# A change to a kernel

A Trainium2 kernel in raw Bass. Each change is traced through the code before it is run; then its result is given, and at the end why.

## The inputs

The reference program's inputs, by name, type and shape:

~~~text
L0_attn_a_x: float32 [8, 512, 256]
L0_attn_a_Wq: float32 [256, 256]
L0_attn_a_bq: float32 [256]
L0_attn_a_Wk: float32 [256, 256]
L0_attn_a_bk: float32 [256]
L0_attn_a_Wv: float32 [256, 256]
L0_attn_a_bv: float32 [256]
L0_attn_a_Wo: float32 [256, 256]
L0_attn_a_bo: float32 [256]
L0_attn_b_scale1: float32 [256]
L0_attn_b_scale2: float32 [256]
L0_attn_b_wq: float32 [256, 256]
L0_attn_b_wk: float32 [256, 256]
L0_attn_b_wv: float32 [256, 256]
L0_attn_b_wg1: float32 [16, 256]
L0_attn_b_bg1: float32 [16]
L0_attn_b_wg2: float32 [256, 16]
L0_attn_b_bg2: float32 [256]
L0_attn_b_wog: float32 [256, 256]
L0_attn_b_bog: float32 [256]
L0_attn_b_wo: float32 [256, 256]
L0_attn_b_w_gate: float32 [1024, 256]
L0_attn_b_w_up: float32 [1024, 256]
L0_attn_b_w_down: float32 [256, 1024]
L0_ffn_router_w: float32 [16, 256]
L0_ffn_router_b: float32 [16]
L0_ffn_w1: float32 [1024, 256]
L0_ffn_b1: float32 [1024]
L0_ffn_w2: float32 [256, 1024]
L0_ffn_b2: float32 [256]
~~~

## The kernel

This version passes the check below. Parts that the changes do not touch are left out, as marked.

~~~python
from contextlib import ExitStack
import concourse.bass as bass
from concourse import mybir
ALU = mybir.AluOpType
ACT = mybir.ActivationFunctionType
AX_X = mybir.AxisListType.X
F32 = mybir.dt.float32
F32R = mybir.dt.float32r
BF16 = mybir.dt.bfloat16
P = 128
B, L, D = 8, 512, 256
H, DH = 16, 16
NC = D // P
NT = L // P
HU = P // DH
NPAIR = HU // 2
NMS = NPAIR * NT
HG = 4
# ... lines 19 to 27 left out
PASSES = ((0, 0), (0, 1), (1, 0))
QUAD = 32
BELOW_OUTPUTS = 1360
O_ROWS = (HG - 1) * QUAD + OR
# ... lines 32 to 38 left out
NE, TOPK = 16, 4
# ... lines 40 to 44 left out
GATE_TEMP = 16.0
# ... lines 46 to 64 left out
class Link:
    def __init__(self, eng, sem, const):
        self.eng, self.sem, self.const, self.base, self.n = eng, sem, const, 0, 0
    def __call__(self, ins, alone=False):
        ins.then_inc(self.sem, 1)
# ... lines 70 to 80 left out
def split_home(nc, sb, name, shape):
    with ExitStack() as own:
        raw = own.enter_context(nc.sbuf_tensor(f"{name}_raw", shape, F32))
    lo = sb(f"{name}_lo", shape, F32R)
    return (sb(f"{name}_hi", shape, F32R), lo), raw
def attention(nc, ctx, dram, sb, ps, sem, const):
    stays = lambda name, shape, dt: ctx.enter_context(nc.sbuf_tensor(name, shape, dt))
    w1, w1_raw = split_home(nc, stays, "w1", [P, NC, HID])
    w2, w2_raw = split_home(nc, stays, "w2", [P, NM, D])
    w_r = stays("w_r", [P, NC, 2 * NE], F32R)
    expand = stays("expand", [P, HID], BF16)
    rb_all, b2_all = stays("rb_all", [P, NE], F32), stays("b2_all", [P, D], F32)
    rw_raw = stays("rw_raw", [P, NC, NE], F32)
    ffn_pieces = [(dram["w1"][c * P:(c + 1) * P, :], [t[:, c, :] for t in w1], w1_raw[:, c, :])
                  for c in range(NC)]
    for k in range(2):
        part = slice(k * NM // 2, (k + 1) * NM // 2)
        ffn_pieces.append((dram["w2"][k * NM // 2 * P:(k + 1) * NM // 2 * P, :].rearrange("(m p) n -> p m n", p=P),
                           [t[:, part, :] for t in w2], w2_raw[:, part, :]))
    ffn_pieces.append((dram["rw"].rearrange("(c p) n -> p c n", p=P), [w_r[:, :, 0:NE], w_r[:, :, NE:2 * NE]], rw_raw[:, :, :]))
# ... lines 101 to 111 left out
    w_q = [sb(f"wq_a{i}", [P, NC, D], F32R) for i in range(2)]
    w_k = [sb(f"wk_a{i}", [P, NC, D], F32R) for i in range(2)]
    w_v = sb("wv_a", [P, NC, D], F32)
    x_in = sb("x_in", [P, NT, D], F32)
    xn = sb("xn", [P, NT, D], F32)
# ... lines 117 to 136 left out
    bv_all = sb("bv_all", [P, D], F32)
# ... lines 138 to 141 left out
    oa = sb("oa", [P, B * NT, D], F32)
    selT = sb("selT", [P, NT, P], F32)
    w_o = [sb(f"wo_a{i}", [P, NC, D], F32R) for i in range(2)]
    bo_all = sb("bo_all", [P, D], F32)
# ... lines 146 to 148 left out
    bank = [ps[:, k, :] for k in range(8)]
    o_bank, misc = bank[6], bank[7]
# ... lines 151 to 170 left out
    def number(u, b, g, kind, left_out=()):
        count = lambda names: sum(t not in left_out for t in names)
        names = lambda u, g: [t for t, _, _ in tasks_of(u, g)]
# ... lines 174 to 178 left out
        both = [count(names(u, g)) for u, g in ((2, 0), (1, 1))]
# ... lines 180 to 190 left out
    def stack_one(eng, which, par, j, done):
        hi, lo = qk_hi[par][which], qk_lo[par][which]
        for r, src in enumerate(((hi, hi, lo), (hi, lo, hi))[which]):
            for e in range(2):
                eng.dma_start((q_st, k_st)[which][par][64 * e + DH * r:64 * e + DH * r + DH, j, :].bitcast(F32),
                              src[(2 * j + e) * DH:(2 * j + e + 1) * DH, :].bitcast(F32)).then_inc(done[par][j], 16)
    def sp(eng):
        ld = lambda out, in_, s: eng.dma_start(out, in_).then_inc(s, 16)
        ld(x_in[:, :, :], dram["x"][0].rearrange("(t p) c -> p t c", p=P), x_loaded)
        for n, name in enumerate(("Wq", "Wk", "Wo")):
            ld(stage[n], dram[name].rearrange("(c p) n -> p c n", p=P), stage_in[n])
        ld(w_v[:, :, :], dram["Wv"].rearrange("(c p) n -> p c n", p=P), w_in)
        ld(bv_all[:, :], dram["bv"].partition_broadcast(P), w_in)
        ld(bo_all[:, :], dram["bo"].partition_broadcast(P), w_in)
        for src, _, raw in ffn_pieces:
            ld(raw, src, ffn_raw)
        for out, in_ in ((rb_all[:, :], dram["rb"].rearrange("n o -> (o n)").partition_broadcast(P)),
                         (b2_all[:, :], dram["b2"].partition_broadcast(P))):
            ld(out, in_, ffn_small)
        def m_rows(w, par):
            eng.wait_ge(m_ready, w + 1)
            for r in range(2):
                at = 3 * DH + r
                ld(q_st[par][at:at + 65:64, :, :].bitcast(F32), m_rows_sb[HU * r:HU * (r + 1), :], m_in)
            ld(dram["spars"][bass.ds(w * HU, HU), :].rearrange("(j e) l -> e j l", e=2),
               m_rows_sb[2 * HU:3 * HU, :], max_out)
        def last_rows(w, par):
            eng.wait_ge(m_ready, w + 1)
            for r in range(2):
                at = 3 * DH + r
                ld(q_st[par][at:at + 65:64, :, :].bitcast(F32), m_rows_sb[HU * r:HU * (r + 1), :], m_in)
            for e in range(2):
                at = 2 * HU + e * NPAIR
                ld(maxes[w * HU + e:(w + 1) * HU:2, :], m_rows_sb[at:at + NPAIR, :], sp_in)
        def mean_row(w, par):
            eng.wait_ge(mean_ready, w + 1)
            ld(means_dram[bass.ds(w * HU, HU), :], mean_sb[par][:, :], mean_out[par])
# ... lines 228 to 239 left out
        def unit(u, b, g):
# ... lines 241 to 245 left out
            if is_last(u, 2) and not is_last(u, 1):
                eng.wait_ge(max_out, 16 * (2 * B - 1))
                ld(maxes[0:(2 * B - 1) * HU, :], dram["spars"][0:(2 * B - 1) * HU, :], sp_in)
                for par in range(2):
                    eng.wait_ge(mean_out[par], 16 * B)
                ld(means[:, :], means_dram[:, :], sp_in)
# ... lines 252 to 265 left out
    def pool(eng):
# ... lines 267 to 274 left out
        def normalise(n, x_no, load):
# ... lines 276 to 278 left out
            if x_no is not None:
# ... lines 280 to 302 left out
        def ffn_low(n):
            _, ws, raw = ffn_pieces[n]
            eng.wait_ge(ffn_hi, n + 1)
            g_.tensor_tensor(ws[1], raw, ws[0].bitcast(F32), ALU.subtract).then_inc(ffn_lo, 1)
        def spread(n):
# ... lines 308 to 310 left out
            base, pattern, mult = ((0, [[1, HID]], -HID // NE), (HID // NE - 1, [[-1, HID]], HID // NE))[n - 1]
# ... lines 312 to 314 left out
        def bias_rows(n):
            row = lambda k: b1_rest[QUAD * k:QUAD * k + 1, :]
            if n == 0:
                with nc.allow_non_contiguous_dma(reason="4 KB once"):
                    g_.dma_start(row(1).rearrange("q (m p) -> q m p", p=P),
                                 dram["b1"].rearrange("p m -> m p").unsqueeze(0)).then_inc(b1_in, 16)
# ... lines 321 to 324 left out
        def bias_part(n):
            eng.wait_ge(b1_copied, 32)
            row = slice(QUAD * (n + 1), QUAD * (n + 1) + 1)
            eng.wait_ge(expand_made, (3, 4, 7)[n])
            for k in range(n):
# ... lines 330 to 332 left out
                g_.tensor_tensor(b1_rest[row, :], b1_rest[row, :], b1_part[row, :],
                                 ALU.subtract).then_inc(expand_made, 1)
# ... lines 335 to 358 left out
    def dve(eng):
        v = nc.vector
        link = Link(eng, dve_link, const)
# ... lines 362 to 375 left out
        def x_low(c, n):
            eng.wait_ge(x_hi_ready, n)
            v.tensor_tensor(xT_lo[:, c, :], misc[:, :], xT_hi[:, c, :].bitcast(F32),
                            ALU.subtract).then_inc(misc_free, 1)
        def low(which, w, par, freed):
            g = par
            bias = (bq, bk)[which]
            eng.wait_ge(hi_ready, 2 * w + which + 1)
            last = v.scalar_tensor_tensor(qk_lo[par][which][:, :], misc[:, :], bias[:, g:g + 1],
                                          qk_hi[par][which][:, :].bitcast(F32), ALU.add, ALU.subtract)
# ... lines 386 to 393 left out
            v.tensor_tensor(kmean_w[1][:, 0:HU], kmean[:, :], kmean_w[0][:, 0:HU].bitcast(F32),
                            ALU.subtract).then_inc(kmean_ready, 1)
        def values(g, no):
            eng.wait_ge(task_done, no + 1)
            v.tensor_tensor(vz[g][:, :, :, 0:DH],
                            misc[:, :].rearrange("p (t h d) -> p t h d", t=NT, d=DH),
                            bv_all[:, g * P:(g + 1) * P].rearrange("p (h d) -> p h d", d=DH).unsqueeze(
                                1).to_broadcast([P, NT, HU, DH]), ALU.add).then_inc(misc_free, 1)
        def score_max(n, odd, par, h):
# ... lines 403 to 405 left out
            v.tensor_reduce(mc[par][:, qt, 2 * HU + j:MC:NPAIR], ps[:, at:at + 2, :], AX_X,
                            ALU.max).then_inc(max_done, 1)
        def minus_max(n, par):
            eng.wait_ge(max_done, n + 1)
            hi, lo, top = (mc[par][:, :, HU * r:HU * (r + 1)] for r in range(3))
            link(v.tensor_scalar(hi.bitcast(F32R), top, -1.0, None, ALU.mult))
            v.scalar_tensor_tensor(lo.bitcast(F32R), top, -1.0, hi, ALU.mult, ALU.subtract).then_inc(mc_ready, 1)
        def outputs(b, g, gr, no):
            eng.wait_ge(task_done, no + 1)
            src = misc[:, :].rearrange("p (t h c) -> p t h c", t=NT, h=HG)
            link(v.reciprocal(rden[:, :, :], src[:, :, :, DH]))
            at = g * P + gr * HG * DH
            out = oa[:, bass.ts(b, NT), at:at + HG * DH].rearrange("p t (h d) -> p t h d", h=HG)
            v.tensor_tensor(out, src[:, :, :, 0:DH],
                            rden[:, :, :].unsqueeze(3).to_broadcast([P, NT, HG, DH]),
                            ALU.mult).then_inc(misc_free, 1)
        def split_weight(n, w, scale):
            eng.wait_ge(stage_in[n], 16)
            link(v.tensor_scalar(w[0][:, :, :], stage[n], scale, None, ALU.mult))
            return v.scalar_tensor_tensor(w[1][:, :, :], stage[n], scale, w[0][:, :, :].bitcast(F32),
                                          ALU.mult, ALU.subtract)
# ... lines 427 to 469 left out
        def next_max(u, b, g, k):
            at = slot(u, b, g, k)
            if at is None:
                return
            _, par, h = at
# ... lines 475 to 489 left out
        def choose(rounds):
            if not rounds:
                return
            if rounds[0] == 0:
                eng.wait_ge(sp_in, 64)
                link(v.tensor_tensor(race[:, PADS:], means[:, ::-1], maxes[:, ::-1], ALU.subtract))
            for _ in rounds:
# ... lines 497 to 523 left out
        v.tensor_copy(selT[:, :, :], bank[0][:, :].rearrange("p (t r) -> p t r", t=NT)).then_inc(selT_ready, 1)
        return link
    def act(eng):
# ... lines 527 to 533 left out
        def high(which, par, no):
            bias = (bq, bk)[which]
            eng.wait_ge(task_done, no + 1)
            a.activation(qk_hi[par][which][:, :], misc[:, :], ACT.Identity,
                         bias=bias[:, par:par + 1]).then_inc(hi_ready, 1)
# ... lines 539 to 552 left out
        def exps(u, p, half):
# ... lines 554 to 557 left out
            a.activation(pT[p % 2][half][:, :, :], ps[:, 4:6, :], ACT.Exp).then_inc(exp_done, 1)
# ... lines 559 to 594 left out
        for p in range(NGR):
# ... lines 596 to 598 left out
            if p < len(ffn_pieces):
                _, ws, raw = ffn_pieces[p]
                a.activation(ws[0], raw, ACT.Copy).then_inc(ffn_hi, 1)
# ... lines 602 to 610 left out
    def pe(eng):
        t_ = nc.tensor
        def x_task(c):
            for t in range(NT):
                last = t_.transpose(misc[:, t * P:(t + 1) * P], xn[:, t, c * P:(c + 1) * P], ident[:, :])
            return last
        def qk_task(which, g):
            w = (w_q, w_k)[which]
            n = 0
            for c in range(NC):
                for i, k in PASSES:
                    last = t_.matmul(misc[:, :], w[i][:, c, g * P:(g + 1) * P], xT_parts[k][:, c, :],
                                     start=n == 0, stop=n == NC * len(PASSES) - 1)
                    n += 1
            return last
        def v_task(g):
            for t in range(NT):
                for c in range(NC):
                    last = t_.matmul(misc[:, t * P:(t + 1) * P], xT[:, c, t * P:(t + 1) * P],
                                     w_v[:, c, g * P:(g + 1) * P], start=c == 0, stop=c == NC - 1)
            return last
        def mean_task(par):
            for n, (i, k) in enumerate(PASSES):
                last = t_.matmul(misc[:, :], kmean_w[i][:, :], (qk_hi, qk_lo)[k][par][0][:, :],
                                 start=n == 0, stop=n == len(PASSES) - 1)
            return last
        def mx_task(par):
            for t in range(NT):
                last = t_.transpose(misc[0:MC, t * P:(t + 1) * P], mc[par][:, t, :], ident[:, :])
            return last
        def o_task(gr):
            n = O_ROWS
            for t in range(NT):
                last = t_.transpose(misc[:, t * P:t * P + n], oT[gr][0:n, t * P:(t + 1) * P],
                                    ident[0:n, 0:n])
            return last
        def scores(n, odd, par, w_b, h):
# ... lines 648 to 653 left out
            for e in range(2):
                last = t_.matmul(bank[2 * odd + e][:, :],
# ... lines 656 to 658 left out
        def scores_T(u, par, p, half):
# ... lines 660 to 665 left out
            for e in range(2):
                last = t_.matmul(bank[4 + e][:, :], k_st[par][64 * e:64 * e + 64, j, kt * P:(kt + 1) * P],
                                 q_st[par][64 * e:64 * e + 64, j, :], start=True, stop=True)
            last.then_inc(sT_done, 1)
        def products(u, g, p):
# ... lines 671 to 675 left out
            for q in range(HG):
                at = QUAD * q
                last = t_.matmul(o_bank[at:at + OR, :], vz[g][:, kt, HG * gr + q, :],
# ... lines 679 to 713 left out
        def task(u, b, g, t):
            names = [k for k, _, _ in tasks_of(u, g)]
# ... lines 716 to 746 left out
        def next_scores(u, b, g, k):
            at = slot(u, b, g, k)
            if at is None:
# ... lines 750 to 781 left out
        for t in range(NT):
            last = t_.transpose(bank[0][:, t * P:(t + 1) * P], sel[:, t * P:(t + 1) * P], ident[:, :])
        last.then_inc(selT_done, 1)
    return locals()
def project(nc, dram, sb, ps, sem, const, A):
# ... lines 787 to 800 left out
def group(n):
    lt, half = divmod(n, 2)
    return lt, half, slice(half * (B // 2) * NT + lt, (half + 1) * (B // 2) * NT, NT)
# ... lines 804 to 808 left out
def merged(a, b, places):
    out, n = [], 0
    for k, name in enumerate(a):
        while n < len(b) and places[n] <= k:
            out.append(b[n])
            n += 1
        out.append(name)
# ... lines 816 to 824 left out
for _n in range(NGROUP):
    _s = _n % 2
    _other = chain(1 - _s) if _n + 1 < NGROUP else Z_START
    for _name in merged(hidden(_s), _other, FILL if _n + 1 < NGROUP else [9, 11, 15, 16]):
        BEFORE.append((_name, 0 if _name[0] == "z" else (_n + 1) // 2 if _name in _other else _n // 2))
        if _name == f"f{_s}.m1" and _n == NGROUP - 2:
            BEFORE.append(("pads", 0))
# ... lines 832 to 842 left out
def block_part(nc, dram, sb, ps, sem, const):
# ... lines 844 to 846 left out
    w1, w2, w_r, expand = given["w1"], given["w2"], given["w_r"], given["expand"]
    rb_all, b2_all = given["rb_all"], given["b2_all"]
    def two(name, shape):
        return [sb(f"{name}{i}", shape, F32R) for i in range(2)]
    x = [sb(f"x{s}", [P, NT, D], F32) for s in range(2)]
    tok = [sb(f"tok{s}", [P, NT, D], F32) for s in range(2)]
    xT = [two(f"xT_b{s}", [P, NC, L]) for s in range(2)]
    w = sb("w", [P, NC, L], F32)
    hf = [[w[:, 0, :]], [sb(f"hf1{k}", [P, L], F32) for k in range(2)]]
    with ExitStack() as own:
        og = own.enter_context(nc.sbuf_tensor("og", [P, NT, D], F32))
    h = [[[sb(f"h{s}{k}{a}", [P, L], F32R) for a in range(2)] for k in range(2)] for s in range(2)]
    maskT = [sb(f"maskT{s}", [P, L], BF16) for s in range(2)]
    lg = [sb(f"lg{s}", [P, NT, TOPK + NE], F32) for s in range(2)]
    lg_out = [sb(f"lg_out{s}", [P, NT, TOPK + NE], F32) for s in range(2)]
    top8 = [sb(f"top8_b{s}", [P, NT, 8], F32) for s in range(2)]
    lmax = [sb(f"lmax{s}", [P, NT], F32) for s in range(2)]
    mask = [sb(f"mask{s}", [P, NT, NE], F32) for s in range(2)]
    stat = [sb(f"stat_b{s}", [P, NT, 6], F32) for s in range(2)]
    mv = [sb(f"mv_b{s}", [P, NT, 2], F32) for s in range(2)]
# ... lines 867 to 873 stand in the diff
    head_sum = sb("head_sum", [P, P], F32)
    W = {n: split_home(nc, sb, f"{n}_b", [P, NC, HID] if n != "w_down" else [P, NM, D])
         for n in ("w_gate", "w_up", "w_down")}
    W |= {n: split_home(nc, sb, f"{n}_b", [P, NC, D]) for n in ("wk", "wq", "wv", "wog")}
    y = sb("y", [P, NT, D], F32)
    qT, kT, vT = (sb(n, [P, NC, L], F32) for n in ("qT", "kT", "vT"))
# ... lines 880 to 890 stand in the diff
        return {k: sem(f"{name}_{k}") for k in kinds}
    T = [site(f"turn{s}", "src", "tr", "hi", "lo") for s in range(2)]
    proj = [site(f"proj{s}", "biased", "wo", "x2") for s in range(2)]
    ffn_kinds = ("var", "rstd", "biased", "rt", "mk", "mt", "mtb", "up", "relu", "hl", "dm")
    F = [site("ffn0", *ffn_kinds), site("ffn1", *ffn_kinds)]
    Z = site("z", "var", "rstd", "rn", "ghs", "out", "cv", "og", "ogb", "ogs")
    R = site("rec", "kd", "pr", "hs", "w")
    O = site("o", "os", "ot", "sq", "var", "rs", "wo", "y")
    G = site("g", "ss", "rn", "xy", "gate", "silu", "up", "pd", "hh", "hl", "dm")
    f1_out = sem("f1_out")
    def turn(k, second):
        return 2 * k + second
    def z_turn(i, second):
        return turn(i + FIRST, second)
    ACC = [0, 4]
    RING = [2, 6]
    SUMS = [ACC[0], RING[0]]
    x1_in = [sem(f"b_x1_in{s}") for s in range(2)]
    x2_out = [sem(f"b_x2_out{s}") for s in range(2)]
    x_in, x_out = sem("b_x_in"), sem("b_x_out")
    pads_cleared, late_hi, late_lo = sem("b_pads_cleared"), sem("b_late_hi"), sem("b_late_lo")
    small_in, b_init = sem("b_small_in"), sem("b_init")
    dve_link = sem("b_dve_link")
    late = []
    def whole(name):
        (hi, lo), raw = W[name]
        late.append((dram[name].rearrange("(c p) n -> p c n", p=P), hi[:, :, :], lo[:, :, :], raw[:, :, :]))
    for name in ("wk", "wq", "wv", "wog"):
        whole(name)
    for name in ("w_gate", "w_up"):
        (hi, lo), raw = W[name]
        for c in range(NC):
            late.append((dram[name][c * P:(c + 1) * P, :], hi[:, c, :], lo[:, c, :], raw[:, c, :]))
    for k in range(2):
        part = slice(k * NM // 2, (k + 1) * NM // 2)
        late.append((dram["w_down"][k * NM // 2 * P:(k + 1) * NM // 2 * P, :].rearrange("(m p) n -> p m n", p=P),
# ... lines 927 to 940 stand in the diff
    def weights_pool(eng):
        eng.wait_ge(*const["units_done"])
    def sp(eng):
        def ld(out, in_, s):
            eng.dma_start(out, in_).then_inc(s, 16)
        def load_group(n):
            ld(x[n % 2][:, :, :], dram["x_tiles"][:, group(n)[2], :], x1_in[n % 2])
        def load(i):
            for e in range(2):
                ld(x[0][e * PB:(e + 1) * PB, :, :], dram["x1_blocks"][e, bass.ts(i, PB), :, :], x_in)
        def store(j):
            eng.wait_ge(f1_out, j + 1)
            for e in range(2):
                ld(dram["out_blocks"][e, bass.ts(j, PB), :, :], tok[0][e * PB:(e + 1) * PB, :, :], x_out)
        load_group(0)
        load_group(1)
        for out, in_ in small:
            ld(out, in_, small_in)
        for src, _, _, raw in late[:NLATE]:
            ld(raw, src, late_raw)
        for n in range(NGROUP):
            s, k = n % 2, n // 2
            eng.wait_ge(proj[s]["x2"], k + 1)
            ld(dram["x1_tiles"][:, group(n)[2], :], x[s][:, :, :], x2_out[s])
            if n + 2 < NGROUP:
                eng.wait_ge(x2_out[s], 16 * (k + 1))
# ... lines 967 to 974 stand in the diff
        eng.wait_ge(x2_out[1], 16 * FIRST)
        with eng.Fori(1, NBLK) as i:
            eng.wait_ge(G["xy"], i)
            load(i)
            store(i - 1)
        store(NBLK - 1)
        eng.wait_ge(x_out, 32 * (NBLK + 1))
    def run(eng, parts, link=None, per=0):
        z_names = set(Z_STREAM)
        at = lambda name, j: j + FIRST if name[0] == "f" else j
        for name, k in BEFORE:
            if name in parts:
                parts[name](k)
        with eng.Fori(1, NBLK) as i:
            if link:
                link.enter(i - 1, per)
            for name in MERGED:
                if name in parts:
                    parts[name](i if name in z_names else at(name, i - 1))
            if link:
# ... lines 995 to 998 left out
    def pool(eng):
        g = nc.gpsimd
        def power(src, dst, half, wait, done, i):
            eng.wait_ge(wait, i + 1)
            g.tensor_tensor(dst, src, half, ALU.pow).then_inc(done, 1)
        def std(s, S, i):
            power(ve[s][:, :], rstd[s][:, :], minus_half[:, 0:NT], S["var"], S["rstd"], i)
        def late_low(n):
            _, hi, lo, raw = late[n]
            if n == CENTRED:
                eng.wait_ge(*late_in(n))
                heads = raw.rearrange("p c (h d) -> p c h d", d=DH)
                total = v_mean[:, :, :].rearrange("p c (h d) -> p c h d", d=1)
                g.tensor_tensor(total, heads[:, :, :, 0:1], heads[:, :, :, 1:2], ALU.add).then_inc(centred, 1)
                for d in range(2, DH):
                    eng.wait_ge(centred, d - 1)
                    g.tensor_tensor(total, total, heads[:, :, :, d:d + 1], ALU.add).then_inc(centred, 1)
                eng.wait_ge(centred, DH - 1)
                g.tensor_scalar(v_mean[:, :, :], v_mean[:, :, :], 1.0 / DH, None, ALU.mult).then_inc(centred, 1)
                eng.wait_ge(centred, DH)
                for c in range(NC):
                    g.tensor_tensor(heads[:, c, :, :], heads[:, c, :, :],
# ... lines 1021 to 1034 stand in the diff
                            ALU.add).then_inc(proj[s]["biased"], 1)
        def ffn_ln(i, s):
            std(s, F[s], i)
            eng.wait_ge(T[s]["src"], turn(i, 1) + 1)
            g.tensor_tensor(x[s][:, :, :], x[s][:, :, :], b2_all[:, :].unsqueeze(1).to_broadcast([P, NT, D]),
                            ALU.add).then_inc(F[s]["biased"], 1)
        def head_sums(i):
            hs3 = head_sum[:, :].rearrange("p (h d) -> p h d", h=HU)
            g.memset(head_sum[:, :], 1.0).then_inc(b_init, 1)
            for n, (base, pattern, mult) in enumerate(((0, [[-DH, HU], [0, DH]], 1),
                                                       (DH - 1, [[DH, HU], [0, DH]], -1))):
                eng.wait_ge(b_init, n + 1)
                g.affine_select(out=hs3, in_=hs3, compare_op=ALU.is_ge, fill=0.0, base=base, pattern=pattern,
                                channel_multiplier=mult).then_inc(b_init, 1)
        def rec(i, t):
            if t == 1:
                eng.wait_ge(Z["cv"], NOUT * (i + 1))
            eng.wait_ge(R["pr"], T8 * i + t)
            keys = kT[:, :, 0:PB * t].rearrange("p c (s n) -> p c s n", s=t)
            decay = aT[:, :, PB * t:PB * (t + 1)].unsqueeze(2).to_broadcast([P, NC, t, PB])
            g.tensor_tensor(keys, keys, decay, ALU.mult).then_inc(R["kd"], 1)
        def z_stats(i):
            std(0, Z, i)
            g.tensor_tensor(root[:, :], mv[0][:, :, 1], plus_half[:, 0:NT], ALU.pow).then_inc(Z["rn"], 1)
# ... lines 1059 to 1066 left out
        def low_h(i, s, m, S, done):
            eng.wait_ge(S[done], NM * i + m + 1)
            hi, lo = h[s][m % 2]
            g.tensor_tensor(lo[:, :], hf[s][m % 2][:, :], hi[:, :].bitcast(F32), ALU.subtract).then_inc(S["hl"], 1)
        parts = {"pads": pads, "z.ready": head_sums, "z.ln": z_stats,
                 "o.rms": out_rms, "o.x": hand_over}
        for n in range(len(late)):
            parts[f"wt{n}"] = lambda i, n=n: late_low(n)
        for t in range(T8 - 1):
            parts[f"rec{t}"] = lambda i, t=t: rec(i, t + 1)
        for s in range(2):
            parts[f"p{s}.x"] = lambda k, s=s: bias(k, s)
            parts[f"f{s}.ln"] = lambda i, s=s: ffn_ln(i, s)
        for m in range(NM):
            parts[f"g.u{m}"] = lambda j, m=m: low_h(j, 1, m, G, "hh")
        run(eng, parts)
    def dve(eng):
        v = nc.vector
        link = Link(eng, dve_link, const)
        def init(i):
            for s in range(2):
                link(v.memset(maskT[s][:, :], 0.0))
                for n in range(3):
                    v.memset(maskT[s][QUAD * (n + 1):QUAD * (n + 1) + 1, :], 1.0)
                last = v.memset(lg[s][:, :, 0:TOPK], BIG)
# ... lines 1092 to 1100 stand in the diff
            lt, half, tiles = group(2 * k + s)
            heads = slice(half * (B // 2) * H, (half + 1) * (B // 2) * H)
            v.tensor_tensor(tok[s][:, :, :].rearrange("p t (h d) -> p t h d", h=H),
                            oa[:, tiles, :].rearrange("p t (h d) -> p t h d", h=H),
                            selT[:, lt, heads].rearrange("p (t h) -> p t h", h=H).unsqueeze(3).to_broadcast(
                                [P, NT, H, DH]), ALU.mult).then_inc(T[s]["src"], 1)
        def add_projected(k, s):
            eng.wait_ge(proj[s]["biased"], k + 1)
            for c in range(2):
                eng.wait_ge(proj[s]["wo"], 2 * k + c + 1)
                rows = x[s][:, 2 * c:2 * c + 2, :]
                last = v.tensor_tensor(rows, ps[:, ACC[s] + c, :].rearrange("p (t c) -> p t c", t=2), rows, ALU.add)
            link(last)
        def layer_norm(i, s, out, S):
            for t in range(NT):
                last = v.bn_stats(stat[s][:, t, :], x[s][:, t, :])
            link(last, alone=True)
            for t in range(NT):
                last = v.bn_aggr(mv[s][:, t, :], stat[s][:, t, :])
            link(last)
            v.tensor_scalar(ve[s][:, :], mv[s][:, :, 1], LN_EPS, None, ALU.add).then_inc(S["var"], 1)
            eng.wait_ge(S["rstd"], i + 1)
            for t in range(NT):
                last = v.tensor_scalar(out[:, t, :], x[s][:, t, :], mv[s][:, t, 0:1], rstd[s][:, t:t + 1],
                                       ALU.subtract, ALU.mult)
            return last
        def z_ln(i):
            eng.wait_ge(x_in, 32 * (i + 1))
            layer_norm(i, 0, y, Z)
# ... lines 1130 to 1135 left out
        def z_rms(i):
            if not isinstance(i, int):
                eng.wait_ge(x_out, 32 * i)
            eng.wait_ge(Z["rn"], i + 1)
            link(v.tensor_tensor(rinv[:, :], root[:, :], rstd[0][:, :], ALU.mult))
            rms_scaled(tok[0], rinv[:, :]).then_inc(T[0]["src"], 1)
        def low(n, s, scale=None):
            for c in range(NC):
                eng.wait_ge(T[s]["hi"], NC * n + c + 1)
                v.scalar_tensor_tensor(xT[s][1][:, c, :], ps[:, RING[s] + c, :],
                                       1.0 if scale is None else scale[:, c:c + 1],
                                       xT[s][0][:, c, :].bitcast(F32), ALU.mult, ALU.subtract).then_inc(T[s]["lo"], 1)
        def add_down(i, s, S, out=None):
            out = out or x[s]
            eng.wait_ge(S["dm"], NM * (i + 1))
            for k in range(2):
                rows = x[s][:, 2 * k:2 * k + 2, :]
                last = v.tensor_tensor(out[:, 2 * k:2 * k + 2, :],
                                       ps[:, ACC[s] + k, :].rearrange("p (t c) -> p t c", t=2), rows, ALU.add)
            return last
        def choose(i, s):
            S = F[s]
            eng.wait_ge(S["rt"], i + 1)
            out = ps[:, RING[s] + 1, 0:NT * 2 * NE].rearrange("p (t e) -> p t e", t=NT)
            logits = lg_out[s][:, :, TOPK:]
            link(v.tensor_tensor(logits, out[:, :, NE:], rb_all[:, :].unsqueeze(1).to_broadcast([P, NT, NE]), ALU.add))
            link(v.tensor_tensor(logits, out[:, :, 0:NE], logits, ALU.add))
            link(v.tensor_reduce(lmax[s][:, :], logits, AX_X, ALU.max))
            link(v.tensor_tensor(lg[s][:, :, TOPK:], logits, lmax[s][:, :].unsqueeze(2).to_broadcast([P, NT, NE]),
                                 ALU.subtract))
            link(v.tensor_scalar(lg[s][:, :, TOPK:], lg[s][:, :, TOPK:], UNDER, None, ALU.max), alone=True)
            for t in range(NT):
                last = v.max(top8[s][:, t, :], lg[s][:, t, :])
            link(last, alone=True)
            for t in range(NT):
                last = v.match_replace(lg_out[s][:, t, :], top8[s][:, t, :], lg[s][:, t, :], GONE)
            link(last)
            v.tensor_scalar(mask[s][:, :, :], lg_out[s][:, :, TOPK:], GONE, 1.0, ALU.is_equal,
                            ALU.subtract).then_inc(S["mk"], 1)
        def group_end(k, s):
            eng.wait_ge(F[s]["biased"], k + 1)
            add_down(k, s, F[s]).then_inc(proj[s]["x2"], 1)
        def g_end(j):
            eng.wait_ge(G["xy"], j + 1)
            link(add_down(j, 1, G))
        def f1_end(k):
            if isinstance(k, int) and k < FIRST:
                return group_end(k, 1)
            j = k - FIRST
            eng.wait_ge(F[1]["biased"], k + 1)
            if isinstance(j, int):
                eng.wait_ge(x_out, 32 * (j + 1))
# ... lines 1188 to 1196 stand in the diff
            if t >= 2:
                eng.wait_ge(R["hs"], T8 * i + t - 1)
            v.tensor_tensor(pr[t % 2][:, :, 0:PB * (t + 1)].rearrange("p c (s n) -> p c s n", n=PB),
                            kT[:, :, 0:PB * (t + 1)].rearrange("p c (s n) -> p c s n", n=PB),
                            qT[:, :, PB * t:PB * (t + 1)].unsqueeze(2).to_broadcast([P, NC, t + 1, PB]),
                            ALU.mult).then_inc(R["pr"], 1)
        def rec(i, t):
            if t == 0:
                eng.wait_ge(Z["cv"], NOUT * i + 7)
                product(i, 0)
            if t + 1 < T8:
                product(i, t + 1)
            n = PB * (t + 1)
            eng.wait_ge(R["hs"], T8 * i + t + 1)
            at = SUMS[t % 2]
            out = oT[:, :, PB * t:n]
            if t == 0:
                v.tensor_tensor(out, ps[:, at:at + NC, 0:n], vT[:, :, 0:n], ALU.mult).then_inc(R["w"], 1)
                return
            v.tensor_tensor(w[:, :, 0:n], ps[:, at:at + NC, 0:n], vT[:, :, 0:n], ALU.mult).then_inc(R["w"], 1)
# ... lines 1217 to 1222 left out
        def og_out(i):
            for k in range(2):
                eng.wait_ge(Z["og"], 2 * i + k + 1)
                last = v.tensor_tensor(og[:, 2 * k:2 * k + 2, :],
                                       ps[:, ACC[0] + k, :].rearrange("p (t c) -> p t c", t=2),
                                       bog_all[:, :].unsqueeze(1).to_broadcast([P, 2, D]), ALU.add)
            last.then_inc(Z["ogb"], 1)
        tokh = tok[0][:, :, :].rearrange("p t (h d) -> p (t h) d", d=DH)
        def o_ln(i):
            eng.wait_ge(Z["ogs"], i + 1)
            for k in range(2):
                eng.wait_ge(O["sq"], 2 * i + k + 1)
                last = v.tensor_tensor(tok[0][:, 2 * k:2 * k + 2, :],
                                       ps[:, RING[0] + k, :].rearrange("p (t c) -> p t c", t=2),
# ... lines 1237 to 1245 left out
            v.tensor_tensor(tokh, tokh, rs[:, :].unsqueeze(2).to_broadcast([P, NT * H, DH]),
                            ALU.mult).then_inc(T[0]["src"], 1)
        def o_add(i):
            for k in range(2):
                eng.wait_ge(O["wo"], 2 * i + k + 1)
                rows = y[:, 2 * k:2 * k + 2, :]
                v.tensor_tensor(rows, ps[:, ACC[0] + k, :].rearrange("p (t c) -> p t c", t=2), rows,
                                ALU.add).then_inc(O["y"], 1)
        def o_rms(i):
# ... lines 1255 to 1257 left out
            rms_scaled(tok[1], rstd[0][:, :]).then_inc(T[1]["src"], 1)
        def hidden_low(i, s, m):
            eng.wait_ge(F[s]["relu"], NM * i + m + 1)
            hi, lo = h[s][m % 2]
            v.scalar_tensor_tensor(lo[:, :], ps[:, RING[s] + m % 2, :], 0.0, hi[:, :].bitcast(F32), ALU.max,
                                   ALU.subtract).then_inc(F[s]["hl"], 1)
        def gated(j, m):
            eng.wait_ge(G["silu"], NM * j + m + 1)
            eng.wait_ge(G["up"], NM * j + m + 1)
            buf = hf[1][m % 2][:, :]
            v.tensor_tensor(buf, ps[:, RING[1] + 1, :], buf, ALU.mult).then_inc(G["pd"], 1)
# ... lines 1269 to 1272 left out
        parts = {"init": init, "z.ready": z_ready, "z.ln": z_ln, "z.rms": z_rms, "z.T": lambda i: low(z_turn(i, 0), 0, s1),
                 "z.o0": gate_in, "og": og_out, "o.ln": o_ln, "o.T": lambda i: low(z_turn(i, 1), 0),
                 "o.wo": o_add, "o.rms": o_rms, "g.T": lambda j: low(z_turn(j, 0), 1, s2), "g.end": g_end,
                 "f0.end": lambda k: group_end(k, 0), "f1.end": f1_end}
        for s in range(2):
# ... lines 1278 to 1280 left out
            parts[f"f{s}.ln"] = lambda k, s=s: layer_norm(k, s, tok[s], F[s]).then_inc(T[s]["src"], 1)
# ... lines 1282 to 1290 left out
    def act(eng):
        a = nc.scalar
        def high(n, s, scale=None):
            for c in range(NC):
                eng.wait_ge(T[s]["tr"], NC * n + c + 1)
                out, src = xT[s][0][:, c, :], ps[:, RING[s] + c, :]
                if scale is None:
                    a.activation(out, src, ACT.Copy).then_inc(T[s]["hi"], 1)
                else:
                    a.activation(out, src, ACT.Identity, scale=scale[:, c:c + 1]).then_inc(T[s]["hi"], 1)
        def late_high(n):
            _, hi, _, raw = late[n]
            eng.wait_ge(*late_in(n))
            if n == CENTRED:
                eng.wait_ge(centred, DH + NC)
            a.activation(hi, raw, ACT.Copy).then_inc(late_hi, 1)
        def mask_out(i, s):
            eng.wait_ge(F[s]["mt"], i + 1)
            a.activation(maskT[s][0:NE, :], ps[0:NE, RING[s] + 1, :], ACT.Copy).then_inc(F[s]["mtb"], 1)
        def relu(i, s, m):
            eng.wait_ge(F[s]["up"], NM * i + m + 1)
            if m >= 2:
                eng.wait_ge(F[s]["dm"], NM * i + m - 1)
            a.activation(h[s][m % 2][0][:, :], ps[:, RING[s] + m % 2, :], ACT.Relu).then_inc(F[s]["relu"], 1)
        def projection(i, n):
# ... lines 1316 to 1322 stand in the diff
            else:
                ins = a.activation(aT[:, n - 7, :], src, ACT.Sigmoid, bias=bg2[:, n - 7:n - 6], scale=1.0 / GATE_TEMP)
            ins.then_inc(Z["cv"], 1)
        def og_silu(i):
            eng.wait_ge(Z["ogb"], i + 1)
            a.activation(og[:, :, :], og[:, :, :], ACT.Silu).then_inc(Z["ogs"], 1)
        def silu(j, m):
            eng.wait_ge(G["gate"], NM * j + m + 1)
            if m >= 2:
                eng.wait_ge(G["hl"], NM * j + m - 1)
            a.activation(hf[1][m % 2][:, :], ps[:, RING[1], :], ACT.Silu).then_inc(G["silu"], 1)
        def o_squares(i):
            for k in range(2):
                eng.wait_ge(O["ot"], 2 * i + k + 1)
                a.activation(sq_rows[:, 2 * k:2 * k + 2, :],
                             ps[:, RING[0] + k, :].rearrange("p (t c) -> p t c", t=2), ACT.Square).then_inc(O["sq"], 1)
        def y_squares(i):
            for k in range(2):
                eng.wait_ge(O["y"], 2 * i + k + 1)
                for t in (2 * k, 2 * k + 1):
                    last = a.activation(sq_rows[:, t, :], y[:, t, :], ACT.Square, scale=float(D) ** -0.5,
# ... lines 1344 to 1348 left out
        parts = {"z.ready": lambda i: eng.wait_ge(small_in, 16 * len(small)),
                 "z.T": lambda i: high(z_turn(i, 0), 0, s1), "og": og_silu, "o.mean": o_squares, "o.ln": deviation,
                 "o.wo": y_squares,
                 "o.T": lambda i: high(z_turn(i, 1), 0), "g.T": lambda j: high(z_turn(j, 0), 1, s2)}
        for n in range(len(late)):
# ... lines 1354 to 1366 left out
    def pe(eng):
        t_ = nc.tensor
        def transposed(n, s):
            eng.wait_ge(T[s]["src"], n + 1)
            for c in range(NC):
                for t in range(NT):
                    last = t_.transpose(ps[:, RING[s] + c, t * P:(t + 1) * P], tok[s][:, t, c * P:(c + 1) * P],
# ... lines 1374 to 1379 left out
        def channels(bank, ws, m, s, close=True):
            n = 0
            for c in range(NC):
                for a, k in PASSES:
                    last = t_.matmul(ps[:, bank, :], ws[a][:, c, m * P:(m + 1) * P], xT[s][k][:, c, :],
                                     start=n == 0, stop=close and n == NC * len(PASSES) - 1)
                    n += 1
            return last
        def rows(ws, s, done):
            for t in range(NT):
                n = 0
                for c in range(NC):
                    for a, k in PASSES:
                        last = t_.matmul(ps[:, ACC[s] + t // 2, (t % 2) * D:(t % 2 + 1) * D],
                                         xT[s][a][:, c, t * P:(t + 1) * P], ws[k][:, c, :],
                                         start=n == 0, stop=n == NC * len(PASSES) - 1)
# ... lines 1396 to 1398 left out
        def projected(k, s):
            eng.wait_ge(T[s]["lo"], NC * (turn(k, 0) + 1))
            rows(w_oa, s, proj[s]["wo"])
        def down(i, s, m, ws, S):
            eng.wait_ge(S["hl"], NM * i + m + 1)
            for t in range(NT):
                for n, (a, k) in enumerate(PASSES):
                    last = t_.matmul(ps[:, ACC[s] + t // 2, (t % 2) * D:(t % 2 + 1) * D],
                                     h[s][m % 2][a][:, t * P:(t + 1) * P], ws[k][:, m, :],
                                     start=m == 0 and n == 0 and t % 2 == 0,
                                     stop=m == NM - 1 and n == len(PASSES) - 1, skip_group_check=True)
            last.then_inc(S["dm"], 1)
        def router(i, s):
            eng.wait_ge(T[s]["lo"], NC * (turn(i, 1) + 1))
            for t in range(NT):
                at = 2 * NE * t
                for n in range(2 * NC):
                    c, k = divmod(n, 2)
                    last = t_.matmul(ps[:, RING[s] + 1, at:at + (NE if k else 2 * NE)],
                                     xT[s][k][:, c, t * P:(t + 1) * P], w_r[:, c, 0:NE if k else 2 * NE],
                                     start=n == 0, stop=n == 2 * NC - 1, skip_group_check=True)
            last.then_inc(F[s]["rt"], 1)
        def masks(i, s):
            eng.wait_ge(F[s]["mk"], i + 1)
            for t in range(NT):
                last = t_.transpose(ps[0:NE, RING[s] + 1, t * P:(t + 1) * P], mask[s][:, t, :], ident[:, :])
            last.then_inc(F[s]["mt"], 1)
        def ffn(i, s, m):
            if m == 1:
                eng.wait_ge(F[s]["mtb"], i + 1)
            if m >= 2:
                eng.wait_ge(F[s]["hl"], NM * i + m - 1)
            bank = RING[s] + m % 2
            if m:
                channels(bank, w1, m, s, close=False)
            else:
                eng.wait_ge(F[s]["mtb"], i + 1)
            t_.matmul(ps[:, bank, :], expand[:, m * P:(m + 1) * P], maskT[s][:, :],
                      start=False, stop=True).then_inc(F[s]["up"], 1)
        outs = [(w_g1, 0)] + [(ws, c) for c in range(NC) for ws in (w_k, w_q, w_v)]
        def projection(i, n):
            if n == 0:
                eng.wait_ge(T[0]["lo"], NC * (z_turn(i, 0) + 1))
            else:
                if n >= 2:
                    eng.wait_ge(Z["cv"], NOUT * i + n - 1)
            bank = RING[0] + n % 2
            if n < len(outs):
                channels(bank, *outs[n], 0).then_inc(Z["out"], 1)
# ... lines 1448 to 1457 stand in the diff
        def rec(i, t):
            eng.wait_ge(R["pr"], T8 * i + t + 1)
            if t == 0:
                eng.wait_ge(Z["ogb"], i + 1)
            if t == 1:
                eng.wait_ge(Z["cv"], NOUT * (i + 1))
            if t >= 2:
                eng.wait_ge(R["w"], T8 * i + t - 1)
            for c in range(NC):
                last = t_.matmul(ps[:, SUMS[t % 2] + c, 0:PB * (t + 1)], head_sum[:, :],
                                 pr[t % 2][:, c, 0:PB * (t + 1)], start=True, stop=True)
            last.then_inc(R["hs"], 1)
        def o_back(i):
            eng.wait_ge(O["os"], i + 1)
            for t in range(NT):
                for c in range(NC):
                    at = (t % 2) * D + c * P
                    last = t_.transpose(ps[:, RING[0] + t // 2, at:at + P], oT[:, c, t * P:(t + 1) * P], ident[:, :])
                if t % 2:
                    last.then_inc(O["ot"], 1)
        def o_wo(i):
            eng.wait_ge(T[0]["lo"], NC * (z_turn(i, 1) + 1))
            rows(w_o, 0, O["wo"])
        def gate(j, m):
            if m == 0:
                eng.wait_ge(T[1]["lo"], NC * (z_turn(j, 0) + 1))
# ... lines 1484 to 1490 left out
        def weights_in(i):
            eng.wait_ge(late_lo, len(late))
# ... lines 1493 to 1518 left out
def build(nc, dram):
    ctx = ExitStack()
    with ctx:
        sb = lambda name, shape, dt: ctx.enter_context(nc.sbuf_tensor(name, shape, dt))
        sem = lambda name: ctx.enter_context(nc.semaphore(name))
        ps = ctx.enter_context(nc.psum_tensor("ps", [P, 8, 512], F32))
# ... lines 1525 to 1532 left out
        with arena:
            A = attention(nc, ctx, dram, sb_a, ps, sem, const)
            A2 = project(nc, dram, sb_a, ps, sem, const, A)
# ... lines 1536 to 1538 left out
        BB = block_part(nc, dram, second, ps, sem, const)
        block = ctx.enter_context(nc.Block())
        @block.sync
        def _(eng):
# ... lines 1543 to 1546 left out
        def _(eng):
# ... lines 1548 to 1558 left out
        def _(eng):
# ... lines 1560 to 1565 left out
        def _(eng):
# ... lines 1567 to 1570 left out
        def _(eng):
# ... lines 1572 to 1574 left out
_NAMES = {"x": "L0_attn_a_x", "Wq": "L0_attn_a_Wq", "Wk": "L0_attn_a_Wk", "Wv": "L0_attn_a_Wv", "Wo": "L0_attn_a_Wo",
# ... lines 1576 to 1578 left out
          "wog": "L0_attn_b_wog", "wo": "L0_attn_b_wo", "wg1": "L0_attn_b_wg1", "wg2": "L0_attn_b_wg2",
          "bg1": "L0_attn_b_bg1", "bg2": "L0_attn_b_bg2", "bog": "L0_attn_b_bog", "s1": "L0_attn_b_scale1",
          "s2": "L0_attn_b_scale2", "w_gate": "L0_attn_b_w_gate", "w_up": "L0_attn_b_w_up", "w_down": "L0_attn_b_w_down"}
_TRANSPOSED = ("w1", "w2", "rw", "wq", "wk", "wv", "wog", "wo", "wg1", "wg2", "w_gate", "w_up", "w_down")
_COLUMNS = ("bq", "bk", "b1", "bg2", "s1", "s2")
_ONE_COLUMN = ("rb", "bg1")
def kernel(**inputs):
# ... lines 1586 to 1590 left out
    arrays, dram = {}, {}
# ... lines 1592 to 1601 left out
        dram[key] = nc.dram_tensor(f"in_{key}_dram", a.shape, _mybir.dt.from_np(a.dtype), kind="ExternalInput").ap()
    out = nc.dram_tensor("out_dram", (B, L, D), F32, kind="ExternalOutput").ap()
    x1 = nc.dram_tensor("x1_dram", (B, L, D), F32).ap()
# ... lines 1605 to 1612 left out
~~~

## The check

Each version is built for the chip and then run in the instruction-level simulator with its race detector on. The run must end, and the outputs must be finite and agree with the reference within bounds. A version can fail by a data race, a semaphore race, a deadlock, NaN or inf, wrong values, a read of memory that it has not written, or a refusal by the build. The simulator fills memory that was never written with NaN and refuses most reads of bytes that still belong to an earlier tile.

## Change 1, to the kernel above

~~~diff
--- before.py
+++ after.py
@@ -867,7 +867,7 @@
     ve = [sb(f"ve_b{s}", [P, NT], F32) for s in range(2)]
     rstd = [sb(f"rstd_b{s}", [P, NT], F32) for s in range(2)]
     bg2, s1, s2 = sb("bg2", [P, NC], F32), sb("s1", [P, NC], F32), sb("s2", [P, NC], F32)
-    bg1, bog_all = sb("bg1", [NE, 1], F32), sb("bog_all", [P, D], F32)
+    bg1, bog_all = sb("bg1", [P, 1], F32), sb("bog_all", [P, D], F32)
     mu, var, rs = (sb(n, [P, NT * H], F32) for n in ("mu", "var", "rs"))
     rinv, root, squares = (sb(n, [P, NT], F32) for n in ("rinv", "root", "squares"))
     v_mean = sb("v_mean", [P, NC, H], F32)
@@ -880,11 +880,11 @@
     oT = sb("oT_b", [P, NC, L], F32)
     aT = sb("aT", [P, NC, L], F32)
     prs = sb("pr", [P, NC, L], F32)
-    gT = two("gT", [P, L])
+    gT = sb("gT", [P, L], F32R)
     W["wo"] = split_home(nc, sb, "wo_b", [P, NC, D])
     w_gate, w_up, w_down, w_k, w_q, w_v, w_og, w_o = (pair for pair, _ in W.values())
-    w_g1, w_g2 = two("w_g1", [P, NC, P]), two("w_g2", [P, D])
-    g1_raw, g2_raw = sb("g1_raw", [P, NC, NE], F32), sb("g2_raw", [NE, D], F32)
+    w_g1, w_g2 = two("w_g1", [P, NC, P]), sb("w_g2", [P, D], F32R)
+    g1_raw, g2_raw = sb("g1_raw", [P, NC, NE], F32), sb("g2_raw", [P, D], F32)
     sq_rows = prs[:, :, :].rearrange("p a (b c) -> p (a b) c", c=D)
     pr = [prs, tok[0][:, :, :].rearrange("p (a b) c -> p a (b c)", a=NC)]
     def site(name, *kinds):
@@ -927,14 +927,20 @@
                      *(t[:, part, :] for t in (*w_down, W["w_down"][1]))))
     NLATE = len(late)
     whole("wo")
-    late.append((dram["wg1"].rearrange("(c p) n -> p c n", p=P), *(t[:, :, 0:NE] for t in w_g1), g1_raw[:, :, :]))
-    late.append((dram["wg2"], *(t[0:NE, :] for t in w_g2), g2_raw[:, :]))
+    thrice = [t[:, :, 0:3 * QUAD].rearrange("p c (r n) -> p c r n", n=QUAD)[:, :, :, 0:NE] for t in w_g1]
+    late.append((None, *thrice, g1_raw[:, :, :].unsqueeze(2).to_broadcast([P, NC, 3, NE])))
+    late.append((None, w_g2[:, :], w_g2[QUAD:2 * QUAD, :], g2_raw[:, :]))
+    last_loads = [(raw, src) for src, _, _, raw in late[NLATE:] if src is not None]
+    last_loads.append((g1_raw[:, :, :], dram["wg1"].rearrange("(c p) n -> p c n", p=P)))
+    for r in range(3):
+        last_loads.append((g2_raw[QUAD * r:QUAD * r + NE, :], dram["wg2"]))
+        last_loads.append((bg1[QUAD * r:QUAD * r + NE, :], dram["bg1"]))
     CENTRED = 2
     centred = sem("b_centred")
     late_raw, last_raw = sem("b_late_raw"), sem("b_last_raw")
     def late_in(n):
-        return (late_raw, 16 * NLATE) if n < NLATE else (last_raw, 16 * (len(late) - NLATE))
-    small = [(t[:, :], dram[name]) for name, t in (("bg2", bg2), ("s1", s1), ("s2", s2), ("bg1", bg1))]
+        return (late_raw, 16 * NLATE) if n < NLATE else (last_raw, 16 * len(last_loads))
+    small = [(t[:, :], dram[name]) for name, t in (("bg2", bg2), ("s1", s1), ("s2", s2))]
     small += [(bog_all[:, :], dram["bog"].partition_broadcast(P))]
     def weights_act(eng):
         eng.wait_ge(*const["units_done"])
@@ -967,8 +973,8 @@
                 load_group(n + 2)
             if n == NGROUP - 2:
                 eng.wait_ge(pads_cleared, 1)
-                for src, _, _, raw in late[NLATE:]:
-                    ld(raw, src, last_raw)
+                for out, in_ in last_loads:
+                    ld(out, in_, last_raw)
                 eng.wait_ge(x2_out[0], 16 * FIRST)
                 eng.wait_ge(x2_out[1], 16)
                 load(0)
@@ -1021,14 +1027,18 @@
                                     v_mean[:, c, :].unsqueeze(2).to_broadcast([P, H, DH]),
                                     ALU.subtract).then_inc(centred, 1)
             eng.wait_ge(late_hi, n + 1)
+            if n == len(late) - 1:
+                eng.wait_ge(late_lo, n)
+                raw, hi = g2_raw[QUAD:2 * QUAD, :], lo
             g.tensor_tensor(lo, raw, hi.bitcast(F32), ALU.subtract).then_inc(late_lo, 1)
+            if n == len(late) - 1:
+                eng.wait_ge(late_lo, n + 1)
         def pads(i):
             eng.wait_ge(proj[1]["wo"], 2 * FIRST)
             for t in w_g1:
                 g.memset(t[:, :, :].bitcast(F32), 0.0)
-            for t in w_g2:
-                last = g.memset(t[:, :].bitcast(F32), 0.0)
-            last.then_inc(pads_cleared, 1)
+            g.memset(bg1[:, :], 0.0)
+            g.memset(g2_raw[:, :], 0.0).then_inc(pads_cleared, 1)
         def bias(k, s):
             eng.wait_ge(x1_in[s], 16 * (k + 1))
             g.tensor_tensor(x[s][:, :, :], x[s][:, :, :], bo_all[:, :].unsqueeze(1).to_broadcast([P, NT, D]),
@@ -1092,9 +1102,6 @@
             link(last)
             v.memset(const["tiny"][:, 0:1], 0.0).then_inc(x_out, 32)
         def z_ready(i):
-            for t in gT:
-                last = v.memset(t[:, :].bitcast(F32), 0.0)
-            link(last)
             eng.wait_ge(small_in, 16 * len(small))
             link(v.tensor_scalar(bg2[:, :], bg2[:, :], 1.0 / GATE_TEMP, None, ALU.mult))
         def masked(k, s):
@@ -1188,9 +1195,10 @@
             add_down(k, 1, F[1], tok[0]).then_inc(f1_out, 1)
         def gate_in(i):
             eng.wait_ge(Z["cv"], NOUT * i + 1)
-            g_in = hf[0][0][0:NE, :]
-            link(v.tensor_copy(gT[0][0:NE, :], g_in))
-            v.tensor_tensor(gT[1][0:NE, :], g_in, gT[0][0:NE, :].bitcast(F32), ALU.subtract).then_inc(Z["ghs"], 1)
+            g_in, low_rows = hf[0][0], slice(2 * QUAD, P)
+            link(v.tensor_copy(gT[:, :], g_in))
+            v.tensor_tensor(gT[low_rows, :], g_in[low_rows, :], gT[low_rows, :].bitcast(F32),
+                            ALU.subtract).then_inc(Z["ghs"], 1)
         def product(i, t):
             if t:
                 eng.wait_ge(R["kd"], (T8 - 1) * i + t)
@@ -1316,7 +1324,7 @@
             eng.wait_ge(Z["out"], NOUT * i + n + 1)
             src = ps[:, RING[0] + n % 2, :]
             if n == 0:
-                ins = a.activation(hf[0][0][0:NE, :], src[0:NE, :], ACT.Silu, bias=bg1[:, :])
+                ins = a.activation(hf[0][0], src, ACT.Silu, bias=bg1[:, :])
             elif n < 7:
                 c, k = divmod(n - 1, 3)
                 ins = a.activation((kT, qT, vT)[k][:, c, :], src, ACT.Copy)
@@ -1448,10 +1456,8 @@
                 return
             eng.wait_ge(Z["ghs"], i + 1)
             c = n - len(outs)
-            for k, (a, b) in enumerate(PASSES):
-                last = t_.matmul(ps[:, bank, :], w_g2[a][:, c * P:(c + 1) * P], gT[b][:, :],
-                                 start=k == 0, stop=k == len(PASSES) - 1)
-            last.then_inc(Z["out"], 1)
+            t_.matmul(ps[:, bank, :], w_g2[:, c * P:(c + 1) * P], gT[:, :],
+                      start=True, stop=True).then_inc(Z["out"], 1)
         def gate_rows(i):
             eng.wait_ge(T[0]["lo"], NC * (z_turn(i, 0) + 1))
             rows(w_og, 0, Z["og"])
~~~

### Trace

1. The hunks, in diff order.
 - `bg1` grows to `[P, 1]`.
 - `gT` becomes one F32R tile, `w_g2` becomes one F32R `[P, D]`, and `g2_raw` becomes `[P, D]`.
 - The last two `late` entries get source None. `thrice` views `w_g1`, and `last_loads` is new.
 - `late_in` counts `len(last_loads)`, and `small` loses `bg1`.
 - SP issues `last_loads` after `pads_cleared`.
 - `late_low` gets a special last piece and two waits on `late_lo`.
 - `pads` clears `w_g1`, `bg1` and `g2_raw`.
 - `z_ready` loses the `gT` memsets and their link.
 - `gate_in` works on 128 rows, then on rows 64 to 127.
 - ACT's Silu covers all rows.
 - PE's three gate matmuls become one.

2. Arithmetic of the packed matmul. The old products by `PASSES` are w_hi·g_hi, w_hi·g_lo and w_lo·g_hi. In the new tiles, ACT copies all of `g2_raw` into `w_g2` as hi, and Pool then turns rows 32:64 into lo. `gate_in` copies all rows as hi, then turns rows 64:128 into lo. Block 0 gives hi·hi, block 32 gives w_lo·g_hi, and block 64 gives w_hi·g_lo. All three products are there, once each.

3. Are the rows between the blocks zero? `g2_raw` is memset over 128 rows and loaded at 0:16, 32:48 and 64:80, so `w_g2` rows 16:32, 48:64 and 80:128 are 0. On the moving side, `w_g1` is memset whole and `thrice` fills columns 0:16, 32:48 and 64:80. The other PSUM rows are therefore 0, the bias there is the memset 0 of `bg1`, and the Silu of that is finite. Neither operand holds an unwritten row; a zero meets a finite number.

4. Shapes. `t[:, :, 0:96]` split with n=32 and cut to 16 gives [128, 2, 3, 16]. The raw `g1_raw[...].unsqueeze(2).to_broadcast([P, NC, 3, NE])` has the same shape with a zero step. That is three free dimensions on ACT and on Pool. `rec` on Pool already takes `[P, NC, t, PB]` with a broadcast decay, so a Pool operand of this form is used in the printed kernel. The operands are SBUF, as Pool requires.

5. Does the load count agree? `late[NLATE:]` holds `wo`, wg1 and wg2; only `wo` has a source. `last_loads` is 1 + 1 + 3·2 = 8. SP issues 8 with `ld(out, in_, last_raw)`, each adding 16, and `late_in` waits for 128, the full total. All eight share one semaphore, so a partial value would prove nothing, but only the total is awaited. `small` has 4 entries, and both waiters use `16 * len(small)`.

6. `bg1` changes its loader; is it ordered before ACT's Silu? ACT's `late_high` for the pieces after NLATE waits `last_raw` 128, which covers the `bg1` loads. ACT's projection 0 waits `Z["out"]` from PE, whose `weights_in` needs `late_lo` at `len(late)`, which needs ACT's last `late_hi`. So ACT has passed that 128 first. The memset of its other rows is ordered by Pool, `pads_cleared`, SP and `last_raw`. Only the last memset increments, but each Pool core takes its instructions in order, so full completion of the last covers its predecessors.

7. `late_low` for the last piece, with N = `len(late)` and n = N−1. It waits `late_hi` N, then `late_lo` N−1. The earlier calls, the CENTRED one included, each add one `late_lo`, so N−1 is reachable provided this call comes last; the list that orders the `wt` names is left out, though the existing `late_hi` counts need ascending order too. Then `raw, hi = g2_raw[QUAD:2 * QUAD, :], lo` makes it w_g2[32:64] = g2_raw[32:64] − w_g2[32:64], an elementwise exact in-place operation starting at partition 32. Its increment makes `late_lo` N, and the final wait for N is then met by itself. PE sees both ACT's rows and Pool's rows through `late_lo`.

8. `gate_in`. `link(v.tensor_copy(gT[:, :], g_in))` keeps its link before the subtract that reads `gT`. The subtract's two SBUF inputs both start at partition 64, one quadrant, so the hang that the Trainium skill describes for VectorE inputs in different quadrants does not arise. `ghs` increments on the later VectorE instruction, after the linked copy. For reuse at i+1, `Z["cv"]` at NOUT·i+1 follows PE's projection 0 of that block, which PE runs after the previous block's reads of `gT`.

9. Does widening the Silu to all rows of `hf[0][0] = w[:, 0, :]` expose a new overlap? DVE's `rec` writes `w[:, :, 0:n]` on every partition, rows 0:16 included, so the old narrow write already met the same instructions. The waits that kept 16 rows apart keep 128 apart. Apart from the subtract in `gate_in`, which reads rows 64 to 127 behind `Z["cv"]`, no other printed user takes just the upper rows of `w`.

10. The removed `z_ready` memsets. They gave `gT` its zero padding and one link. `gT` is now written in full by `gate_in` before `ghs`, and PE waits `ghs`. The next instruction there reads only `bg2`, behind `small_in`. The link count falls by one before the loop; `gate_in` keeps one per trip, so the per-trip number does not move. `Link` carries its running base, although its body is left out.

11. PE: one matmul, K=128, M=128, N=512 into one bank, `start=True, stop=True`, and F32R on both sides. It increments `Z["out"]` once, as the old last pass did. `Z["cv"]` waits for the bank are untouched.

12. Placement. One 2 KiB `gT` half and one 1 KiB `w_g2` half vanish; `g2_raw` keeps its bytes per partition, as does `bg1`. So `wo`, `w_g1` and what follows move down by 2 KiB. Could they now lie on attention buffers still in use? SP writes `wo` only after `pads_cleared`, and `pads` waits `proj[1]["wo"]` at `2 * FIRST`, the last projection of stream 1. By then the reads of `oa`, `selT` and the projection weights feeding it are finished, and PE finishes in program order. Pool's own reads of `bo_all` depend on the place of `pads` in `BEFORE`, whose inputs are left out. The base addresses are also left out, so this is the part not fully closed; no printed line shows a conflict.

13. Weighing. The riskiest new access is the in-place rewrite of `w_g2[32:64]`, closed by `eng.wait_ge(late_hi, n + 1)` before it and `weights_in` after it. The pads, the counts and the three products agree. The moved addresses carry a small remaining risk. The forecast is that it should pass.

Verdict before the run: it passes the check (chance of passing: 85 in 100).

### Result

The version passed the check. It also gave the right result on a Trainium2 chip.

## Why change 1 passed

A near version failed with a data race:

~~~text
RaceCondition: Serialization hazard (Pool instruction with Q7 core 2 reading SBUF partitions 32-47 then Pool instruction with Q7 core 0 reading SBUF partitions 32-47): the earlier instruction is Pool instruction #526 and engine Pool is only synchronized with Pool instructions through #523 when the current instruction issues; two Q7 cores both reading, or both writing, the same 16 SBUF partitions at the same time can corrupt data and hang the Pool engine (seen on trn2 hardware). Make the Pool engine wait for the earlier instruction's completion before it issues the current one.
Earlier instruction:
[cut]
~~~

From that version to this one:

~~~diff
--- before.py
+++ after.py
@@ -1029,6 +1029,9 @@
             eng.wait_ge(late_hi, n + 1)
             if n == len(late) - 1:
+                eng.wait_ge(late_lo, n)
                 raw, hi = g2_raw[QUAD:2 * QUAD, :], lo
             g.tensor_tensor(lo, raw, hi.bitcast(F32), ALU.subtract).then_inc(late_lo, 1)
+            if n == len(late) - 1:
+                eng.wait_ge(late_lo, n + 1)
         def pads(i):
             eng.wait_ge(proj[1]["wo"], 2 * FIRST)
~~~

The place most easily broken is the last `late_low` piece on Pool. With `raw, hi = g2_raw[QUAD:2 * QUAD, :], lo` its operands start at partition 32, so Q7 core 0 serves partitions 32-47. Pool instructions on full tiles start at 0, and there core 2 serves 32-47.

The rule comes from the message: two cores both reading, or both writing, the same 16 partitions at once can corrupt data and hang Pool, so Pool must wait for the earlier instruction's completion. The Trainium skill adds that consecutive Pool instructions are no barrier between cores.

The near version lacks both waits. Its message shows core 2 then core 0 reading 32-47, with Pool synchronized only through #523 when #526 was the earlier instruction. Core 0 on 32-47 means a start at partition 32, and the lines that differ stand only around this subtract, so the later one is this subtract. #526 is likely the subtract of a preceding piece; the message's instruction listing is cut.

Here `eng.wait_ge(late_lo, n)` demands all n earlier `late_lo` increments first, which Pool's own pieces raise. `eng.wait_ge(late_lo, n + 1)` covers the opposite order, this subtract against later start-0 work. Either wait alone: not run. The wait on `late_hi` follows ACT, so it does not show that Pool's previous subtract has completed.

The trace in hindsight. No step decided it fully. Step 7 counted both waits correctly (`late_lo` at N−1, then N) and showed that neither hangs, but never asked what they are for: operands starting at 32 beside operands starting at 0, served by different Q7 cores. That risk stayed unnamed. Step 13 was false in calling the rewrite of `w_g2[32:64]` closed by the `late_hi` wait and `weights_in`: the near version has that `late_hi` wait and still raced, and neither of the two makes Pool wait for its own earlier instruction.

Step 12, "what follows move down by 2 KiB": by its own sums, in allocation order, `wo` and `w_g1` move 2 KiB, but `g1_raw` and `g2_raw` also follow the lost 1 KiB of `w_g2`, so 3 KiB.

Steps 7, 10 and 12 leaned on left-out lines: the order of `wt` names, the body of `Link`, and the addresses and the place of `pads`. The pass settles these doubts for the simulator; on the chip the result came out right.

To carry over. When a Pool compute instruction is moved to operands starting at another partition, such as 32 among instructions starting at 0, check that Pool waits on completion both before it and before the next start-0 instruction touching those partitions.
